# A change to a kernel

A Trainium2 kernel in Tile for eight cores. Each change is traced through the code before it is run; then its result is given, and at the end why.

## The inputs

From the reference program:

~~~python
kernel_name = 'mk_adaln_ffn_d1_seqx_r4_4a0a41'
~~~

The reference program's inputs, by name, type and shape, before any split over the cores:

~~~text
x: bfloat16 [2, 1024, 256]
cond_1024: bfloat16 [2, 256]
L0_cond_Wx: bfloat16 [256, 256]
L0_cond_Wh: bfloat16 [256, 256]
L0_cond_b: bfloat16 [256]
L0_ffn_gate_w: bfloat16 [8, 256]
L0_ffn_wg: bfloat16 [8, 1024, 256]
L0_ffn_wu: bfloat16 [8, 1024, 256]
L0_ffn_wd: bfloat16 [8, 256, 1024]
~~~

## The kernel

This version passes the check below. Parts that the changes do not touch are left out, as marked.

~~~python
import concourse.bass as bass
from concourse import mybir
from concourse.libnrt import (
    PhysicalAddress,
    get_dma_mask_from_physical,
    logical_to_physical_core_id,
)
from concourse.masks import make_identity
BF = mybir.dt.bfloat16
FH = mybir.dt.float16
F32 = mybir.dt.float32
ACT = mybir.ActivationFunctionType
OP = mybir.AluOpType
AX = mybir.AxisListType
L = 4
WARM = 18
STEPS = WARM + L
NG = -(-STEPS // L)
HALO = 32
TT = 128
XC = HALO + TT + L
MAX_DEFECT = 2.0 ** -8
CAP = 96
BIG = 256
NARM = 128
def input_shard_spec():
    return {}
class Jobs(list):
    t = None
def _peer(arm, rank):
    base = arm.logical - arm.logical % 8
    phys = logical_to_physical_core_id(base + rank, arm.node_id_4, trn_type="TRN2")
    legal = get_dma_mask_from_physical(int(arm) % 128, phys)
    return PhysicalAddress.from_phys(phys, node_id=arm.node_id_4), legal
def _pick(legal, first, n):
    out, k = 0, 0
    engines = [e for e in range(16) if legal >> e & 1]
    for i in range(n):
        out |= 1 << engines[(first + i) % len(engines)]
    return out
# ... lines 41 to 57 left out
ROWS = {
# ... lines 59 to 85 left out
def _dense_expert(tc, nc, d, er, hTs, wcol, acc, wn, wT, hidd, pa, wk, identb):
    for kind in range(2):
        nc.sync.dma_start(
            out=wn[kind][:], in_=d[kind][bass.ds(er, 1), :, :].rearrange("o (i p) h -> p (o i) h", p=128)
        )
    nc.sync.dma_start(
        out=wn[2][:], in_=d[2][bass.ds(er, 1), :, :].rearrange("o (t p) i -> p (o t) i", p=128)
    )
    for kind in range(3):
        for q in range(2):
            tpw = pa.tile([128, 1024], BF, name="tpwd", tag="A")
            for n in range(8):
                if kind < 2:
                    src_ = wn[kind][:, n, q * 128 : (q + 1) * 128]
                else:
                    it = q * 4 + n // 2
                    src_ = wn[2][:, n % 2, it * 128 : (it + 1) * 128]
                nc.tensor.transpose(tpw[:, n * 128 : (n + 1) * 128], src_, identb[:])
            nc.vector.tensor_copy(wT[kind][:, 0, q, :], tpw[:])
    wdT = wT[2][:, 0].rearrange("p q (i h) -> p (q i) h", h=256)
    for it in range(8):
        ps_ = []
        for kind in range(2):
            p_ = pa.tile([128, 256], F32, name="GU"[kind] + "d", tag="A")
            for k in range(2):
                nc.tensor.matmul(
                    p_[:], lhsT=wT[kind][:, 0, k, it * 128 : (it + 1) * 128], rhs=hTs[:, k, :],
                    start=(k == 0), stop=(k == 1),
                )
            ps_.append(p_)
        sgd = wk.tile([128, 256], BF, name="sgd")
        nc.scalar.activation(sgd[:], ps_[0][:], ACT.Silu)
        nc.vector.tensor_mul(hidd[:, it, :], ps_[1][:], sgd[:])
    for b in range(2):
        yp = pa.tile([128, 256], F32, name="ypd", tag="A")
        for it in range(8):
            nc.tensor.matmul(
                yp[:], lhsT=hidd[:, it, b * 128 : (b + 1) * 128], rhs=wdT[:, it, :],
                start=(it == 0), stop=(it == 7),
            )
        nc.vector.scalar_tensor_tensor(
            acc[:, b, :], yp[:], wcol(b), acc[:, b, :], op0=OP.mult, op1=OP.add
        )
def _exact(tc, nc, sb, pa, pb, wk, t, x, out, d, wn, wT, hidd):
    Wx, Wh, aug, gwTp, h0x, identb = t
    gwT = sb.tile([128, 2, 8], BF, name="gwTe")
# ... lines 132 to 134 left out
    Wh32 = sb.tile([128, 2, 256], F32, name="Wh32")
    nc.vector.tensor_copy(Wh32[:], Wh[:])
    hc = sb.tile([128, 2, 2], F32, name="hc")
    nc.vector.tensor_copy(hc[:], h0x[:, :, 32:34])
    io8 = sb.tile([128, 8], mybir.dt.int32, name="io8")
    nc.gpsimd.iota(io8[:], pattern=[[1, 8]], base=0, channel_multiplier=0)
    io8f = sb.tile([128, 8], F32, name="io8f")
    nc.vector.tensor_copy(io8f[:], io8[:])
    orow = sb.tile([1, 256], BF, name="orow")
    nc.vector.memset(orow[:], 1.0)
    xb = sb.tile([128, 2, 256], BF, name="xb")
    xTf = sb.tile([128, 2, 256], BF, name="xTf")
    XW = sb.tile([128, 2, 2, 128], F32, name="XW")
    hTf = sb.tile([128, 2, 2, 128], FH, name="hTf")
    m8f = sb.tile([128, 2, 8], F32, name="m8f")
    lsf = sb.tile([128, 2, 8], F32, name="lsf")
    ix = sb.tile([128, 2, 8], mybir.dt.uint32, name="ix")
    ixf = sb.tile([128, 2, 8], F32, name="ixf")
    pr = sb.tile([128, 2, 3], F32, name="pr")
    cw = sb.tile([128, 2, 8], F32, name="cw")
    one2 = sb.tile([128, 2, 8], F32, name="one2")
    acc = sb.tile([128, 2, 256], F32, name="acc2")
    ob = sb.tile([128, 2, 256], BF, name="ob")
    with tc.For_i(0, 8, 1) as i:
# ... lines 159 to 161 left out
        tp = pb.tile([128, 2, 256], BF, name="tpf", tag="B")
# ... lines 163 to 168 left out
        for m in range(2):
            ms = slice(m * 128, (m + 1) * 128)
            px = pa.tile([128, 256], F32, name="px", tag="A")
# ... lines 172 to 175 left out
        with tc.For_i(0, TT, 1) as tt:
            pz = pa.tile([128, 2, 2], F32, name="pz", tag="A")
# ... lines 178 to 183 left out
            z = wk.tile([128, 2, 2], F32, name="z")
# ... lines 185 to 187 left out
        lgf = pb.tile([128, 2, 8], F32, name="lgf", tag="B")
# ... lines 189 to 221 left out
def kernel(tc, ins, outs):
    nc = tc.nc
    E = mybir.EngineType
    with (
        tc.sbuf_pool(name="sb", bufs=1) as sb,
        tc.sbuf_pool(name="wk", bufs=3) as wk,
        tc.psum_pool(name="pa", bufs=4) as pa,
        tc.psum_pool(name="pb", bufs=4) as pb,
        tc.manual_schedule(engines={E.PE, E.Activation, E.DVE, E.SP}),
    ):
        _body(tc, nc, ins, outs[0], sb, wk, pa, pb)
def _body(tc, nc, ins, out, sb, wk, pa, pb):
    x, cond = ins["x"], ins["cond_1024"]
    Wx_d, Wh_d, b_d = ins["L0_cond_Wx"], ins["L0_cond_Wh"], ins["L0_cond_b"]
    gw_d, wg_d, wu_d, wd_d = (
        ins["L0_ffn_gate_w"],
        ins["L0_ffn_wg"],
        ins["L0_ffn_wu"],
        ins["L0_ffn_wd"],
    )
    recv = [sb.tile([128, 4, 2, CAP], FH, name=f"recv{e}") for e in range(2)]
    yrecv = [sb.tile([CAP, 4, 256], BF, name=f"yrecv{e}") for e in range(2)]
    obuf = [[sb.tile([128, 2, 256], BF, name=f"obuf{q}{b}") for b in range(2)] for q in range(4)]
    chkb = sb.tile([128, 8, 12], FH, name="chkb")
    xm = sb.tile([128, 2, 256], BF, name="xm")
    xh = sb.tile([HALO, 2, 256], BF, name="xh")
    Wx = sb.tile([128, 2, 256], BF, name="Wx")
    Wh = sb.tile([128, 2, 256], BF, name="Wh")
    aug = sb.tile([128, 256], BF, name="aug")
    dumb = sb.tile([128, 512], BF, name="dumb")
    warm = sb.tile([128, 1], F32, name="warm")
# ... lines 253 to 266 left out
    def warm_pe(n, w=512):
        for i in range(n):
            nc.tensor.matmul(dps[:, 0:w], lhsT=dumb[:, 0:128], rhs=dumb[:, 0:w], start=True, stop=True)
    dps = pb.tile([128, 512], F32, name="dps", tag="B")
    warm_pe(6)
    warm_pe(1, 384)
    identb = sb.tile([128, 128], BF, name="identb")
    make_identity(nc, identb[:])
    nc.gpsimd.dma_start(out=aug[0:1, :], in_=b_d[None, :])
    small = sb.tile([2, 256], BF, name="small")
    nc.gpsimd.dma_start(out=small[:], in_=cond[:, :])
    gw = sb.tile([8, 256], BF, name="gw")
# ... lines 279 to 281 left out
    for e in range(2):
        for kind, d in ((0, wg_d), (1, wu_d)):
            t = sb.tile([128, 8, 256], BF, name=f"wn{kind}{e}")
            nc.sync.dma_start(
                out=t[:],
                in_=d[bass.ds(j_s + e, 1), :, :].rearrange("o (i p) h -> p (o i) h", p=128),
            )
            wn[kind, e] = t
        t = sb.tile([128, 2, 1024], BF, name=f"wn2{e}")
        nc.sync.dma_start(
            out=t[:],
            in_=wd_d[bass.ds(j_s + e, 1), :, :].rearrange("o (t p) i -> p (o t) i", p=128),
        )
        wn[2, e] = t
    cm = sb.tile([128, 2, 8], F32, name="cm")
# ... lines 297 to 299 left out
    ind = sb.tile([128, 2, XC], BF, name="ind")
    nc.vector.memset(ind[:], 0.0)
    nc.vector.memset(ind[0:1, :, :], 1.0)
    h0x = sb.tile([128, 2, 128], BF, name="h0x")
    nc.gpsimd.memset(h0x[:], 0.0)
    pid_v = nc.vector.partition_id()
    masks = sb.tile([128, 2], F32, name="masks")
    nc.vector.tensor_copy(masks[:], cm[:, :, bass.ds(pid_v, 1)].rearrange("p a b -> p (a b)"))
    nc.vector.tensor_scalar(
        ind[0:1, :, 0:HALO], ind[0:1, :, 0:HALO], masks[0:1, 0:1], None, op0=OP.mult
    )
    nc.vector.tensor_scalar(
        ind[32:34, :, HALO], identb[32:34, 32:34], masks[32:34, 1:2], None, op0=OP.mult
    )
    tri = sb.tile([128, 128], BF, name="tri")
    nc.gpsimd.memset(tri[:], 1.0)
    nc.gpsimd.affine_select(
        out=tri[:], in_=tri[:], pattern=[[1, 128]], compare_op=OP.is_gt, fill=0.0,
        base=0, channel_multiplier=-1,
    )
    nc.gpsimd.affine_select(
        out=tri[:], in_=tri[:], pattern=[[1, 128]], compare_op=OP.not_equal, fill=-float(BIG),
        base=0, channel_multiplier=-1,
    )
    ones = sb.tile([128, 128], BF, name="ones")
    nc.gpsimd.memset(ones[:], 1.0)
    nc.gpsimd.memset(chkb[:], 0.0)
    iota_i = sb.tile([128, CAP, 4], mybir.dt.int32, name="iota_i")
    nc.gpsimd.iota(iota_i[:], pattern=[[1, CAP], [0, 4]], base=-BIG, channel_multiplier=0)
    iota1 = sb.tile([128, CAP, 4], BF, name="iota1")
    nc.gpsimd.tensor_copy(iota1[:], iota_i[:])
    for q in range(4):
        for b in range(2):
            nc.gpsimd.memset(obuf[q][b][:], 0.0)
    xT = sb.tile([128, 2, 2, XC], BF, name="xT")
    nc.gpsimd.memset(xT[:, :, :, HALO + TT :], 0.0)
    for k in range(2):
        tp = pb.tile([128, 2, TT], BF, name="tpx", tag="B")
        for b in range(2):
            nc.tensor.transpose(tp[:, b, :], xm[:, b, k * 128 : (k + 1) * 128], identb[:])
        nc.vector.tensor_copy(xT[:, k, :, HALO : HALO + TT], tp[:])
    tph = pb.tile([128, 2, 2, HALO], BF, name="tph", tag="B")
    for k in range(2):
        for b in range(2):
            nc.tensor.transpose(
                tph[:, k, b, :], xh[:, b, k * 128 : (k + 1) * 128], identb[0:HALO, 0:HALO]
            )
    nc.vector.tensor_scalar(xT[:, :, 0, 0:HALO], tph[:, :, 0, :], masks[:, 0:1], None, op0=OP.mult)
    nc.scalar.activation(xT[:, :, 1, 0:HALO], tph[:, :, 1, :], ACT.Copy, scale=masks[:, 0:1])
    tp0 = pb.tile([128, 2, 2], BF, name="tp0", tag="B")
    for k in range(2):
        nc.tensor.transpose(tp0[:, k, :], small[0:2, k * 128 : (k + 1) * 128], identb[0:2, 0:2])
    nc.vector.tensor_copy(h0x[:, :, 32:34], tp0[:])
    h0m = sb.tile([128, 2, 2], BF, name="h0m")
    nc.vector.tensor_scalar(h0m[:], tp0[:], masks[:, 1:2], None, op0=OP.mult)
    def prefill(g):
        ps = [pa.tile([128, 2, TT], F32, name="ps", tag="A") for b in range(2)]
        w0 = HALO - WARM + L * g
        jobs = []
        for b in range(2):
            for src_ in (0, 1, 2):
                for m in range(2):
                    ms = slice(m * 128, (m + 1) * 128)
                    if src_ < 2:
                        lhsT, rhs = Wx[:, src_, ms], xT[:, src_, b, w0 : w0 + TT]
                    else:
                        lhsT, rhs = aug[:, ms], ind[:, b, w0 : w0 + TT]
                    def job(o=ps[b][:, m, :], lhsT=lhsT, rhs=rhs, first=(src_ == 0 and m == 0)):
                        nc.tensor.matmul(o, lhsT=lhsT, rhs=rhs, start=first, stop=False, skip_group_check=True)
                    jobs.append(job)
        return ps, jobs
    X0 = HALO - WARM + 2 * L
    XW = sb.tile([128, 2, 2, TT + L * (NG - 3)], F32, name="XW")
    def input_part():
        jobs = Jobs()
        xw = XW.shape[-1]
        for b in range(2):
            for src_ in (0, 1, 2):
                for m in range(2):
                    def job(b=b, src_=src_, m=m):
                        if src_ == 0 and m == 0:
                            jobs.t = pb.tile([128, 2, xw], F32, name="psx", tag="B")
                        ms = slice(m * 128, (m + 1) * 128)
                        if src_ < 2:
                            lhsT, rhs = Wx[:, src_, ms], xT[:, src_, b, X0 : X0 + xw]
                        else:
                            lhsT, rhs = aug[:, ms], ind[:, b, X0 : X0 + xw]
                        nc.tensor.matmul(
                            jobs.t[:, m, :], lhsT=lhsT, rhs=rhs, start=(src_ == 0 and m == 0),
                            stop=(src_ == 2), skip_group_check=True,
                        )
                        if src_ == 2 and m == 1:
                            nc.vector.tensor_copy(XW[:, b], jobs.t[:])
                    jobs.append(job)
        return jobs
    def fill(g, b):
        t = pa.tile([128, 2, TT], F32, name="ps", tag="A")
        if g == 2:
            nc.tensor.matmul(
                t[:].rearrange("p m t -> p (m t)"), lhsT=dumb[:, 0:128], rhs=dumb[:, 0 : 2 * TT],
                start=True, stop=False, skip_group_check=True,
            )
        o = L * (g - 2)
        nc.vector.tensor_copy(t[:], XW[:, b, :, o : o + TT])
        return t
    def prefill0(b, s0, s1):
        t = pa.tile([128, 2, s1 - s0, TT // L], F32, name="ps0", tag="A")
        w0 = HALO - WARM
        for src_ in (0, 1, 2):
            for m in range(2):
                ms = slice(m * 128, (m + 1) * 128)
                if src_ < 2:
                    lhsT, rhs = Wx[:, src_, ms], xT[:, src_, b, w0 : w0 + TT]
                else:
                    lhsT, rhs = aug[:, ms], ind[:, b, w0 : w0 + TT]
                nc.tensor.matmul(
                    t[:, m], lhsT=lhsT,
                    rhs=rhs.rearrange("p (c s) -> p s c", s=L)[:, s0:s1, :],
                    start=(src_ == 0 and m == 0), stop=False, skip_group_check=True,
                )
        if s0 <= WARM % L < s1:
            for m in range(2):
                for k in range(2):
                    nc.tensor.matmul(
                        t[:, m, WARM % L - s0, WARM // L : WARM // L + 1],
                        lhsT=Wh[:, k, m * 128 : (m + 1) * 128],
                        rhs=h0m[:, k, b : b + 1], start=False, stop=False, skip_group_check=True,
                    )
        return [t[:, :, s, :] for s in range(s1 - s0)]
    def step_of(t, s):
        return t.rearrange("p m (c s) -> p m c s", s=L)[:, :, :, s]
    tpg = pb.tile([128, 2, 8], BF, name="tpg", tag="B")
    for k in range(2):
        nc.tensor.transpose(tpg[:, k, :], gw[:, k * 128 : (k + 1) * 128], identb[0:8, 0:8])
    warm_pe(1, 128)
    first = [prefill0(b, 0, 1) for b in range(2)]
    gwT = sb.tile([128, 2, 8], BF, name="gwT")
    nc.vector.tensor_copy(
        gwT[:].rearrange("p k (e j) -> p k e j", e=2), tpg[:].rearrange("p k (j e) -> p k e j", e=2)
    )
    identh = sb.tile([128, 128], FH, name="identh")
    nc.vector.tensor_copy(identh[:], identb[:])
    wT = [sb.tile([128, 2, 2, 1024], BF, name=f"wT{kind}") for kind in range(3)]
    wdT = wT[2][:].rearrange("p e q (i h) -> p e (q i) h", h=256)
    late = []
    def wprep():
        for e in range(2):
            for kind in range(3):
                for q in range(2):
                    pool, tag = (pa, "A") if late else (pb, "B")
                    tpw = pool.tile([128, 1024], BF, name="tpw", tag=tag)
                    for n in range(8):
                        if kind < 2:
                            src_ = wn[kind, e][:, n, q * 128 : (q + 1) * 128]
                        else:
                            it = q * 4 + n // 2
                            src_ = wn[2, e][:, n % 2, it * 128 : (it + 1) * 128]
                        nc.tensor.transpose(tpw[:, n * 128 : (n + 1) * 128], src_, identb[:])
                        if n == 7 and (e, kind, q) == (1, 2, 1):
                            nc.scalar.copy(wT[kind][:, e, q, :], tpw[:])
                        elif n == 7:
                            nc.vector.tensor_copy(wT[kind][:, e, q, :], tpw[:])
                        yield
    wp = wprep()
    def state_rows():
        aps = pb.tile([128, 256], F32, name="aps", tag="B")
        for k in range(2):
            nc.tensor.matmul(aps[:], lhsT=h0x[:, k, :], rhs=Wh[:, k, :], start=(k == 0), stop=(k == 1))
        nc.vector.tensor_copy(aug[32:34, :], aps[32:34, :])
    hT = [sb.tile([128, 2, TT], FH, name=f"hT{b}") for b in range(2)]
    hw = [sb.tile([128, 2, 32], FH, name=f"hw{b}") for b in range(2)]
    hs = [None, None]
    lg = th = None
    def route(b):
        for k in range(2):
            nc.tensor.matmul(
                lg[:, b, :], lhsT=hT[b][:, k, :], rhs=gwT[:, k, :],
                start=(b == 0 and k == 0), stop=(k == 1), skip_group_check=True,
            )
        for k in range(2):
            nc.tensor.transpose(th[:, b, k * 128 : (k + 1) * 128], hT[b][:, k, :], identh[:])
    for n in range(STEPS):
        g, s = divmod(n, L)
        if n == 1:
            nxt, jobs = prefill(1)
            jobs = iter(jobs + input_part())
        for b in range(2):
            pv = first[b][s] if g == 0 else step_of(ps[b][:], s)
            if n > 0:
                for m in range(2):
                    for k in range(2):
                        nc.tensor.matmul(
                            pv[:, m, :], lhsT=Wh[:, k, m * 128 : (m + 1) * 128],
                            rhs=hs[b][:, k, :], start=False, stop=(k == 1),
                            skip_group_check=True,
                        )
            if n == WARM - 1:
                hs[b] = hw[b][:]
            elif n < WARM:
                ht = wk.tile([128, 2, 32], FH, name=f"ht{b}")
                hs[b] = ht[:]
            else:
                hs[b] = step_of(hT[b][:], n - WARM)
            nc.scalar.activation(hs[b], pv, ACT.Tanh)
            half = 2 * n + b
            if n == STEPS - 1:
                if b == 0:
                    lg = pb.tile([128, 2, 8], F32, name="lg", tag="B")
                    th = pb.tile([128, 2, 256], FH, name="th", tag="B")
                    for _ in range(3):
                        next(wp, None)
                else:
                    route(0)
                    route(1)
                continue
            if half < 3:
                if half != 1:
                    first[half // 2] += prefill0(half // 2, 1, L)
                else:
                    warm_pe(1, 128)
                continue
            if half == 3:
                state_rows()
                continue
            if n < 6:
                for _ in range(3):
                    next(jobs)()
                continue
            for _ in range(3):
                next(wp, None)
        if 0 < g < NG - 1 and s == 2:
            nxt = [fill(g + 1, b) for b in range(2)]
        if s == L - 1:
            ps = nxt
    late.append(True)
    m8 = sb.tile([128, 2, 8], F32, name="m8")
    sel = sb.tile([128, 2, 8], BF, name="sel")
    for b in range(2):
        nc.vector.max(m8[:, b, :], lg[:, b, :])
        nc.vector.tensor_tensor(
            sel[:, b, :], lg[:, b, :], m8[:, b, 1:2].to_broadcast([128, 8]), op=OP.is_ge
        )
    cnt = pb.tile([128, 2, 8], F32, name="cnt", tag="B")
    nc.tensor.matmul(cnt[:, 0, :], lhsT=tri[:], rhs=sel[:, 0, :], start=True, stop=True, skip_group_check=True)
    nc.tensor.matmul(cnt[:, 1, :], lhsT=ones[:], rhs=sel[:, 0, :], start=False, stop=False, skip_group_check=True)
    nc.tensor.matmul(cnt[:, 1, :], lhsT=tri[:], rhs=sel[:, 1, :], start=False, stop=True, skip_group_check=True)
    htok = sb.tile([128, 2, 256], FH, name="htok")
    for b in range(2):
        nc.scalar.copy(htok[:, b, :], th[:, b, :])
    cnt16 = sb.tile([128, 2, 8], BF, name="cnt16")
    P = [sb.tile([128, 2, CAP, 4], BF, name=f"P{par}") for par in range(2)]
    disp = [sb.tile([128, 4, 2, CAP], FH, name=f"disp{par}") for par in range(2)]
    def spread(t, par, b):
        return t[:, b, None, 4 * par : 4 * par + 4].to_broadcast([128, CAP, 4])
    def one_hot(par, b):
        nc.vector.tensor_tensor(P[par][:, b], iota1[:], spread(cnt16, par, b), op=OP.is_equal)
    def dispatch(par):
        dps_ = [pa.tile([128, CAP, 4], F32, name="dp", tag="A") for k in range(2)]
        for b in range(2):
            for k in range(2):
                nc.tensor.matmul(
                    dps_[k][:].rearrange("p s j -> p (s j)"),
                    lhsT=htok[:, b, k * 128 : (k + 1) * 128],
                    rhs=P[par][:, b].rearrange("p s j -> p (s j)"),
                    start=(b == 0), stop=(b == 1),
                )
        nc.scalar.copy(disp[par][:, :, 0, :], dps_[0][:].rearrange("p s j -> p j s"))
        return lambda: nc.vector.tensor_copy(
            disp[par][:, :, 1, :], dps_[1][:].rearrange("p s j -> p j s")
        )
    nc.vector.tensor_copy(cnt16[:, 0, :], cnt[:, 0, :])
    one_hot(0, 0)
    nc.vector.tensor_copy(cnt16[:, 1, :], cnt[:, 1, :])
    one_hot(0, 1)
    tot = pb.tile([128, 8], F32, name="tot", tag="B")
    for b in range(2):
        nc.tensor.matmul(tot[:], lhsT=ones[:], rhs=sel[:, b, :], start=(b == 0), stop=(b == 1))
    evac = dispatch(0)
    one_hot(1, 0)
    over = sb.tile([1, 16], mybir.dt.int32, name="over")
    tmax = sb.tile([1, 1], F32, name="tmax")
    nc.vector.tensor_reduce(tmax[:], tot[0:1, :], axis=AX.X, op=OP.max)
    nc.vector.tensor_scalar(over[:, 8:9], tmax[:], float(CAP), None, op0=OP.is_gt)
    evac()
    one_hot(1, 1)
    for _ in wp:
        pass
    xr = sb.tile([128, 2, 256], F32, name="xr")
    nc.gpsimd.tensor_copy(xr[:], xm[:])
    dW = (wg_d, wu_d, wd_d)
    wnd = [sb.tile([128, 8, 256], BF, name="wnd0"), sb.tile([128, 8, 256], BF, name="wnd1"),
           sb.tile([128, 2, 1024], BF, name="wnd2")]
    wTd = [sb.tile([128, 1, 2, 1024], BF, name=f"wTd{kind}") for kind in range(3)]
    hidd = sb.tile([128, 8, 256], BF, name="hidd")
    any_over = nc.values_load(over[0:1, 8:9], min_val=0, max_val=1)
    with tc.If(any_over > 0):
        df = sb.tile([128, 2], F32, name="df")
        nc.vector.tensor_sub(df[:], m8[:, :, 0], m8[:, :, 1])
        nc.scalar.activation(df[:], df[:], ACT.Tanh, scale=0.5)
        wf = sb.tile([128, 2], F32, name="wf")
        nc.vector.tensor_scalar(wf[:], df[:], -0.5, 0.5, op0=OP.mult, op1=OP.add)
        wl = sb.tile([128, 2, 8], F32, name="wl")
        nc.vector.tensor_tensor(
            wl[:], lg[:], m8[:, :, 0:1].to_broadcast([128, 2, 8]), op=OP.is_ge
        )
        for b in range(2):
            nc.vector.tensor_scalar(wl[:, b, :], wl[:, b, :], df[:, b : b + 1], None, op0=OP.mult)
            nc.vector.scalar_tensor_tensor(
                wl[:, b, :], sel[:, b, :], wf[:, b : b + 1], wl[:, b, :], op0=OP.mult, op1=OP.add
            )
        nc.vector.scalar_tensor_tensor(
            wl[:], cnt[:], float(CAP - BIG), wl[:], op0=OP.is_ge, op1=OP.mult
        )
        by_e = lambda t: t.rearrange("p (e j) -> p j e", e=2)
        wle = sb.tile([128, 2, 4, 2], F32, name="wle")
        for b in range(2):
            nc.vector.tensor_copy(wle[:, b], by_e(wl[:, b, :]))
        nc.vector.tensor_scalar(
            over[:, 0:8].rearrange("p (j e) -> p j e", e=2), by_e(tot[0:1, :]), float(CAP), None, op0=OP.is_gt
        )
        hTc = sb.tile([128, 2, 2 * TT], FH, name="hTc")
        for b in range(2):
            nc.vector.tensor_copy(hTc[:, :, b * TT : (b + 1) * TT], hT[b][:])
        with tc.For_i(0, 8, 1) as eo:
            this = nc.values_load(over[0:1, bass.ds(eo, 1)], min_val=0, max_val=1)
            with tc.If(this > 0):
                _dense_expert(
                    tc, nc, dW, eo, hTc[:],
                    lambda b: wle[:, b].rearrange("p j e -> p (j e)")[:, bass.ds(eo, 1)],
                    xr, wnd, wTd, hidd, pa, wk, identb,
                )
    dispatch(1)()
    is1 = sb.tile([128, 2, 8], F32, name="is1")
    dl = sb.tile([128, 2], F32, name="dl")
    th1 = sb.tile([128, 2], F32, name="th1")
    w2 = sb.tile([128, 2], F32, name="w2")
    wt = sb.tile([128, 2, 8], F32, name="wt")
    wtb = sb.tile([128, 2, 8], BF, name="wtb")
    nc.vector.tensor_sub(dl[:], m8[:, :, 0], m8[:, :, 1])
    nc.scalar.activation(th1[:], dl[:], ACT.Tanh, scale=0.5)
    def weigh(n):
        if n == 0:
            nc.vector.tensor_tensor(
                is1[:], lg[:], m8[:, :, 0:1].to_broadcast([128, 2, 8]), op=OP.is_ge
            )
            nc.vector.tensor_scalar(w2[:], th1[:], -0.5, 0.5, op0=OP.mult, op1=OP.add)
        elif n == 1:
            for b in range(2):
                nc.vector.tensor_scalar(
                    wt[:, b, :], is1[:, b, :], th1[:, b : b + 1], None, op0=OP.mult
                )
        elif n == 2:
            for b in range(2):
                nc.vector.scalar_tensor_tensor(
                    wtb[:, b, :], sel[:, b, :], w2[:, b : b + 1], wt[:, b, :], op0=OP.mult, op1=OP.add
                )
    Pw = [sb.tile([128, 2, CAP, 4], BF, name=f"Pw{par}") for par in range(2)]
    PT = [sb.tile([CAP, 4, 2, TT], BF, name=f"PT{par}") for par in range(2)]
    def combine_weights(par, b):
        nc.vector.tensor_tensor(Pw[par][:, b], P[par][:, b], spread(wtb, par, b), op=OP.mult)
    def combine_matrix(par):
        for h in range(2):
            tpp = pb.tile([CAP, 2, 2, TT], BF, name="tpp", tag="B")
            for j in range(2):
                for b in range(2):
                    nc.tensor.transpose(tpp[:, j, b, :], Pw[par][:, b, :, 2 * h + j], identb[:])
            if h == 0:
                nc.scalar.copy(PT[par][:, 0:2], tpp[:])
            else:
                nc.vector.tensor_copy(PT[par][:, 2:4], tpp[:])
    groups = [list(range(8))]
    with tc.collective(
        replica_groups=groups,
        shared_outs=[t[:] for t in recv + yrecv + sum(obuf, []) + [chkb]],
        sems=14,
    ) as cc:
        s_d0, s_d1, s_y0, s_y1, s_c, s_done, *s_o = cc.sems
        for par, s_d in ((0, s_d0), (1, s_d1)):
            _die_exchange(
                tc, cc, s_d, s_done,
                lambda r, par=par: recv[par][:, r].rearrange("p k s -> p (k s)"),
                lambda j, par=par: disp[par][:, j].rearrange("p k s -> p (k s)"),
            )
        N = 4 * CAP
        hid = [sb.tile([128, 8, N], BF, name=f"hid{e}") for e in range(2)]
        def gate_up(e, it):
            G = pa.tile([128, N], F32, name="G", tag="A")
            U = pa.tile([128, N], F32, name="U", tag="A")
            for kind, ps_ in ((0, G), (1, U)):
                for k in range(2):
                    nc.tensor.matmul(
                        ps_[:], lhsT=wT[kind][:, e, k, it * 128 : (it + 1) * 128],
                        rhs=recv[e][:, :, k, :], start=(k == 0), stop=(k == 1),
                    )
            sg = wk.tile([128, N], BF, name="sg")
            nc.scalar.activation(sg[:], G[:], ACT.Silu)
            nc.vector.tensor_mul(hid[e][:, it, :], U[:], sg[:])
        def down(e, t):
            yp = pb.tile([128, 256], F32, name="yp", tag="B")
            for it in range(8):
                nc.tensor.matmul(
                    yp[:], lhsT=hid[e][:, it, t * 128 : (t + 1) * 128], rhs=wdT[:, e, it, :],
                    start=(it == 0), stop=(it == 7),
                )
            nc.scalar.copy(ysend[e][:, t, :], yp[:])
        def give_back(e, sem, to):
            _return_rows(
                tc, cc, sem, s_done,
                lambda r, q0, rows, e=e: yrecv[e][q0 : q0 + rows, r, :],
                lambda t, p0, rows, e=e: ysend[e][p0 : p0 + rows, t, :],
                to=to,
            )
        ysend = [sb.tile([128, 3, 256], BF, name=f"ysend{e}") for e in range(2)]
        dd = sb.tile([128, 2, 2, 31], F32, name="dd")
        chk = sb.tile([128, 12], FH, name="chk")
        last = [step_of(hT[b][:], L - 1) for b in range(2)]
        def check(n):
            if n == 0:
                for b in range(2):
                    nc.gpsimd.tensor_sub(dd[:, :, b, :], hw[b][:, :, 1:], last[b][:, :, 0:31])
                nc.vector.tensor_tensor(chk[:, 1:3], m8[:, :, 1], m8[:, :, 2], op=OP.is_equal)
            elif n == 1:
                nc.vector.tensor_reduce(
                    chk[:, 0:1], dd[:], axis=AX.XYZ, op=OP.max, apply_absolute_value=True
                )
                nc.gpsimd.memset(chk[:, 3:4], 0.0)
            elif n == 2:
                for b in range(2):
                    nc.gpsimd.tensor_copy(chk[:, 4 + 2 * b : 6 + 2 * b], hw[b][:, :, 0])
                    nc.gpsimd.tensor_copy(chk[:, 8 + 2 * b : 10 + 2 * b], last[b][:, :, 31])
            else:
                for arm in tc.SwitchCoreId([mybir.EngineType.Pool], n=NARM):
                    me = arm.logical % 8
                    pa0, legal = _peer(arm, 0)
                    tr = [
                        bass.RemoteDMATransfer(
                            dma_engine_mask=_pick(legal, 0, 4),
                            srcs=[bass.Src(chk[:])],
                            dsts=[bass.Dst(chkb[:, me], rid=pa0.rid, pnc=pa0.pnc, write_sem=s_c.sem)],
                        )
                    ]
                    cc.remote_dma_fused(tr, local_sem=s_done)
                    if me == 0:
                        cc.wait_inc(s_c, 32, acquire=[chkb[:]])
        bd = sb.tile([128, 7, 4], F32, name="bd")
        fl = sb.tile([128, 2], F32, name="fl")
        okb = sb.tile([128, 1], BF, name="okb")
        bad = sb.tile([1, 1], mybir.dt.int32, name="bad")
        def verdict(n):
            if n == 0:
                nc.gpsimd.tensor_sub(bd[:], chkb[:, 1:8, 4:8], chkb[:, 0:7, 8:12])
                nc.vector.tensor_reduce(
                    fl[:, 0:1], bd[:], axis=AX.XY, op=OP.max, apply_absolute_value=True
                )
            elif n == 1:
                nc.vector.tensor_reduce(fl[:, 1:2], chkb[:, :, 0:3], axis=AX.XY, op=OP.max)
            elif n == 2:
                nc.vector.tensor_max(fl[:, 0:1], fl[:, 0:1], fl[:, 1:2])
                nc.vector.tensor_scalar(okb[:], fl[:, 0:1], MAX_DEFECT, None, op0=OP.is_le)
            else:
                okn = pb.tile([1, 1], F32, name="okn", tag="B")
                nc.tensor.matmul(okn[:], lhsT=okb[:], rhs=ones[:, 0:1], start=True, stop=True)
                nc.vector.tensor_scalar(bad[:], okn[:], 127.5, None, op0=OP.is_lt)
        cc.wait_inc(s_d0, 16, acquire=[recv[0][:]])
        for it in range(8):
            gate_up(0, it)
            weigh(it)
            if it >= 4:
                check(it - 4)
            if it == 3:
                for n in range(4):
                    combine_weights(n // 2, n % 2)
        cc.wait_inc(s_d1, 16, acquire=[recv[1][:]])
        gate_up(1, 0)
        down(0, 0)
        combine_matrix(0)
        down(0, 1)
        for it in range(1, 8):
            gate_up(1, it)
            if 3 <= it < 6:
                verdict(it - 3)
        down(0, 2)
        verdict(3)
# ... lines 783 to 787 left out
        give_back(1, s_y1, (2, 3))
        combine_matrix(1)
        ops = [pb.tile([128, 256], F32, name="op_", tag="B") for b in range(2)]
        cc.wait_inc(s_y0, 16, acquire=[yrecv[0][:]])
        for e in range(2):
            if e == 1:
                cc.wait_inc(s_y1, 32, acquire=[yrecv[1][:]])
            for b in range(2):
                for j in range(4):
                    nc.tensor.matmul(
                        ops[b][:], lhsT=PT[e][:, j, b, :], rhs=yrecv[e][:, j, :],
                        start=(e == 0 and j == 0), stop=(e == 1 and j == 3),
                    )
        osend = [sb.tile([128, 256], BF, name=f"osend{b}") for b in range(2)]
        for b in range(2):
            nc.vector.tensor_add(osend[b][:], ops[b][:], xr[:, b, :])
        for b in range(2):
            for arm in tc.SwitchCoreId([mybir.EngineType.Pool], n=NARM):
                me = arm.logical % 8
                pa0, legal = _peer(arm, 0)
# ... lines 808 to 837 left out
~~~

## The check

Each version is built for the chip and then run in the instruction-level simulator with its race detector on. The run must end, and the outputs must be finite and agree with the reference within bounds. A version can fail by a data race, a semaphore race, a deadlock, NaN or inf, wrong values, a read of memory that it has not written, or a refusal by the build. The simulator fills memory that was never written with NaN and refuses most reads of bytes that still belong to an earlier tile. Tile gives a tile its slot at its first write; tiles of one tag take their slots in the order in which the code first writes them, while other ready work may be reordered; a deadlock over slots is found when the kernel is built.

## Change 1, to the kernel above

~~~diff
--- before.py
+++ after.py
@@ -311,6 +311,8 @@
     nc.vector.tensor_scalar(
         ind[32:34, :, HALO], identb[32:34, 32:34], masks[32:34, 1:2], None, op0=OP.mult
     )
+    xT = sb.tile([128, 2, 2, XC], BF, name="xT")
+    nc.gpsimd.memset(xT[:, :, :, HALO + TT :], 0.0)
     tri = sb.tile([128, 128], BF, name="tri")
     nc.gpsimd.memset(tri[:], 1.0)
     nc.gpsimd.affine_select(
@@ -331,8 +333,6 @@
     for q in range(4):
         for b in range(2):
             nc.gpsimd.memset(obuf[q][b][:], 0.0)
-    xT = sb.tile([128, 2, 2, XC], BF, name="xT")
-    nc.gpsimd.memset(xT[:, :, :, HALO + TT :], 0.0)
     for k in range(2):
         tp = pb.tile([128, 2, TT], BF, name="tpx", tag="B")
         for b in range(2):
@@ -392,16 +392,17 @@
                             nc.vector.tensor_copy(XW[:, b], jobs.t[:])
                     jobs.append(job)
         return jobs
-    def fill(g, b):
+    def bank(b, mark):
         t = pa.tile([128, 2, TT], F32, name="ps", tag="A")
-        if g == 2:
+        if mark:
             nc.tensor.matmul(
                 t[:].rearrange("p m t -> p (m t)"), lhsT=dumb[:, 0:128], rhs=dumb[:, 0 : 2 * TT],
                 start=True, stop=False, skip_group_check=True,
             )
+        return t
+    def fill(t, g, b):
         o = L * (g - 2)
         nc.vector.tensor_copy(t[:], XW[:, b, :, o : o + TT])
-        return t
     def prefill0(b, s0, s1):
         t = pa.tile([128, 2, s1 - s0, TT // L], F32, name="ps0", tag="A")
         w0 = HALO - WARM
@@ -469,12 +470,13 @@
     hT = [sb.tile([128, 2, TT], FH, name=f"hT{b}") for b in range(2)]
     hw = [sb.tile([128, 2, 32], FH, name=f"hw{b}") for b in range(2)]
     hs = [None, None]
-    lg = th = None
+    later = []
+    lg = [None, None]
     def route(b):
+        lg[b] = pb.tile([128, 8], F32, name=f"lg{b}", tag="B")
         for k in range(2):
             nc.tensor.matmul(
-                lg[:, b, :], lhsT=hT[b][:, k, :], rhs=gwT[:, k, :],
-                start=(b == 0 and k == 0), stop=(k == 1), skip_group_check=True,
+                lg[b][:], lhsT=hT[b][:, k, :], rhs=gwT[:, k, :], start=(k == 0), stop=(k == 1),
             )
         for k in range(2):
             nc.tensor.transpose(th[:, b, k * 128 : (k + 1) * 128], hT[b][:, k, :], identh[:])
@@ -504,12 +506,13 @@
             half = 2 * n + b
             if n == STEPS - 1:
                 if b == 0:
-                    lg = pb.tile([128, 2, 8], F32, name="lg", tag="B")
-                    th = pb.tile([128, 2, 256], FH, name="th", tag="B")
+                    th = pa.tile([128, 2, 256], FH, name="th", tag="A")
                     for _ in range(3):
                         next(wp, None)
                 else:
                     route(0)
+                    for _ in range(2):
+                        next(wp, None)
                     route(1)
                 continue
             if half < 3:
@@ -521,31 +524,49 @@
             if half == 3:
                 state_rows()
                 continue
+            if n == 5:
+                later.append(bank(b, True))
             if n < 6:
                 for _ in range(3):
                     next(jobs)()
                 continue
             for _ in range(3):
                 next(wp, None)
-        if 0 < g < NG - 1 and s == 2:
-            nxt = [fill(g + 1, b) for b in range(2)]
+        if n == 6:
+            nxt = later
+            for b in range(2):
+                fill(nxt[b], 2, b)
+        elif 1 < g < NG - 1 and s == 0:
+            nxt = [bank(b, False) for b in range(2)]
+            for b in range(2):
+                fill(nxt[b], g + 1, b)
         if s == L - 1:
             ps = nxt
     late.append(True)
     m8 = sb.tile([128, 2, 8], F32, name="m8")
     sel = sb.tile([128, 2, 8], BF, name="sel")
     for b in range(2):
-        nc.vector.max(m8[:, b, :], lg[:, b, :])
+        nc.vector.max(m8[:, b, :], lg[b][:])
         nc.vector.tensor_tensor(
-            sel[:, b, :], lg[:, b, :], m8[:, b, 1:2].to_broadcast([128, 8]), op=OP.is_ge
+            sel[:, b, :], lg[b][:], m8[:, b, 1:2].to_broadcast([128, 8]), op=OP.is_ge
         )
-    cnt = pb.tile([128, 2, 8], F32, name="cnt", tag="B")
-    nc.tensor.matmul(cnt[:, 0, :], lhsT=tri[:], rhs=sel[:, 0, :], start=True, stop=True, skip_group_check=True)
-    nc.tensor.matmul(cnt[:, 1, :], lhsT=ones[:], rhs=sel[:, 0, :], start=False, stop=False, skip_group_check=True)
-    nc.tensor.matmul(cnt[:, 1, :], lhsT=tri[:], rhs=sel[:, 1, :], start=False, stop=True, skip_group_check=True)
+    dl = sb.tile([128, 2], F32, name="dl")
+    nc.gpsimd.tensor_sub(dl[:], m8[:, :, 0], m8[:, :, 1])
+    def warm_in(t, n, w):
+        for _ in range(n):
+            nc.tensor.matmul(t[:, 0:w], lhsT=dumb[:, 0:128], rhs=dumb[:, 0:w], start=True, stop=True)
+    cnt = [pb.tile([128, 8], F32, name=f"cnt{b}", tag="B") for b in range(2)]
+    nc.tensor.matmul(cnt[0][:], lhsT=tri[:], rhs=sel[:, 0, :], start=True, stop=True)
+    nc.tensor.matmul(cnt[1][:], lhsT=ones[:], rhs=sel[:, 0, :], start=True, stop=False)
+    nc.tensor.matmul(cnt[1][:], lhsT=tri[:], rhs=sel[:, 1, :], start=False, stop=True)
+    tot = pa.tile([128, 8], F32, name="tot", tag="A")
+    for b in range(2):
+        nc.tensor.matmul(tot[:], lhsT=ones[:], rhs=sel[:, b, :], start=(b == 0), stop=(b == 1))
     htok = sb.tile([128, 2, 256], FH, name="htok")
     for b in range(2):
         nc.scalar.copy(htok[:, b, :], th[:, b, :])
+    th1 = sb.tile([128, 2], F32, name="th1")
+    nc.scalar.activation(th1[:], dl[:], ACT.Tanh, scale=0.5)
     cnt16 = sb.tile([128, 2, 8], BF, name="cnt16")
     P = [sb.tile([128, 2, CAP, 4], BF, name=f"P{par}") for par in range(2)]
     disp = [sb.tile([128, 4, 2, CAP], FH, name=f"disp{par}") for par in range(2)]
@@ -553,8 +574,9 @@
         return t[:, b, None, 4 * par : 4 * par + 4].to_broadcast([128, CAP, 4])
     def one_hot(par, b):
         nc.vector.tensor_tensor(P[par][:, b], iota1[:], spread(cnt16, par, b), op=OP.is_equal)
-    def dispatch(par):
+    def dispatch(par, warm):
         dps_ = [pa.tile([128, CAP, 4], F32, name="dp", tag="A") for k in range(2)]
+        warm_in(dps_[0][:].rearrange("p s j -> p (s j)"), warm, 4 * CAP)
         for b in range(2):
             for k in range(2):
                 nc.tensor.matmul(
@@ -563,96 +585,39 @@
                     rhs=P[par][:, b].rearrange("p s j -> p (s j)"),
                     start=(b == 0), stop=(b == 1),
                 )
-        nc.scalar.copy(disp[par][:, :, 0, :], dps_[0][:].rearrange("p s j -> p j s"))
-        return lambda: nc.vector.tensor_copy(
-            disp[par][:, :, 1, :], dps_[1][:].rearrange("p s j -> p j s")
-        )
-    nc.vector.tensor_copy(cnt16[:, 0, :], cnt[:, 0, :])
+        return dps_
+    def evacuate(par, dps_):
+        for k, n in ((0, 2), (1, 3)):
+            v = dps_[k][:].rearrange("p s j -> p j s")
+            nc.scalar.copy(disp[par][:, 0:n, k, :], v[:, 0:n, :])
+            nc.vector.tensor_copy(disp[par][:, n:4, k, :], v[:, n:4, :])
+    nc.vector.tensor_copy(cnt16[:, 0, :], cnt[0][:])
     one_hot(0, 0)
-    nc.vector.tensor_copy(cnt16[:, 1, :], cnt[:, 1, :])
+    nc.vector.tensor_copy(cnt16[:, 1, :], cnt[1][:])
     one_hot(0, 1)
-    tot = pb.tile([128, 8], F32, name="tot", tag="B")
-    for b in range(2):
-        nc.tensor.matmul(tot[:], lhsT=ones[:], rhs=sel[:, b, :], start=(b == 0), stop=(b == 1))
-    evac = dispatch(0)
+    over = sb.tile([1, 16], mybir.dt.int32, name="over")
+    nc.vector.tensor_scalar(
+        over[:, 0:8].rearrange("p (j e) -> p e j", e=2), tot[0:1, :].rearrange("p (e j) -> p e j", e=2),
+        float(CAP), None, op0=OP.is_gt,
+    )
+    nc.vector.tensor_reduce(over[:, 8:9], over[:, 0:8], axis=AX.X, op=OP.max)
     one_hot(1, 0)
-    over = sb.tile([1, 16], mybir.dt.int32, name="over")
-    tmax = sb.tile([1, 1], F32, name="tmax")
-    nc.vector.tensor_reduce(tmax[:], tot[0:1, :], axis=AX.X, op=OP.max)
-    nc.vector.tensor_scalar(over[:, 8:9], tmax[:], float(CAP), None, op0=OP.is_gt)
-    evac()
     one_hot(1, 1)
-    for _ in wp:
-        pass
-    xr = sb.tile([128, 2, 256], F32, name="xr")
-    nc.gpsimd.tensor_copy(xr[:], xm[:])
-    dW = (wg_d, wu_d, wd_d)
-    wnd = [sb.tile([128, 8, 256], BF, name="wnd0"), sb.tile([128, 8, 256], BF, name="wnd1"),
-           sb.tile([128, 2, 1024], BF, name="wnd2")]
-    wTd = [sb.tile([128, 1, 2, 1024], BF, name=f"wTd{kind}") for kind in range(3)]
-    hidd = sb.tile([128, 8, 256], BF, name="hidd")
-    any_over = nc.values_load(over[0:1, 8:9], min_val=0, max_val=1)
-    with tc.If(any_over > 0):
-        df = sb.tile([128, 2], F32, name="df")
-        nc.vector.tensor_sub(df[:], m8[:, :, 0], m8[:, :, 1])
-        nc.scalar.activation(df[:], df[:], ACT.Tanh, scale=0.5)
-        wf = sb.tile([128, 2], F32, name="wf")
-        nc.vector.tensor_scalar(wf[:], df[:], -0.5, 0.5, op0=OP.mult, op1=OP.add)
-        wl = sb.tile([128, 2, 8], F32, name="wl")
-        nc.vector.tensor_tensor(
-            wl[:], lg[:], m8[:, :, 0:1].to_broadcast([128, 2, 8]), op=OP.is_ge
-        )
-        for b in range(2):
-            nc.vector.tensor_scalar(wl[:, b, :], wl[:, b, :], df[:, b : b + 1], None, op0=OP.mult)
-            nc.vector.scalar_tensor_tensor(
-                wl[:, b, :], sel[:, b, :], wf[:, b : b + 1], wl[:, b, :], op0=OP.mult, op1=OP.add
-            )
-        nc.vector.scalar_tensor_tensor(
-            wl[:], cnt[:], float(CAP - BIG), wl[:], op0=OP.is_ge, op1=OP.mult
-        )
-        by_e = lambda t: t.rearrange("p (e j) -> p j e", e=2)
-        wle = sb.tile([128, 2, 4, 2], F32, name="wle")
-        for b in range(2):
-            nc.vector.tensor_copy(wle[:, b], by_e(wl[:, b, :]))
-        nc.vector.tensor_scalar(
-            over[:, 0:8].rearrange("p (j e) -> p j e", e=2), by_e(tot[0:1, :]), float(CAP), None, op0=OP.is_gt
-        )
-        hTc = sb.tile([128, 2, 2 * TT], FH, name="hTc")
-        for b in range(2):
-            nc.vector.tensor_copy(hTc[:, :, b * TT : (b + 1) * TT], hT[b][:])
-        with tc.For_i(0, 8, 1) as eo:
-            this = nc.values_load(over[0:1, bass.ds(eo, 1)], min_val=0, max_val=1)
-            with tc.If(this > 0):
-                _dense_expert(
-                    tc, nc, dW, eo, hTc[:],
-                    lambda b: wle[:, b].rearrange("p j e -> p (j e)")[:, bass.ds(eo, 1)],
-                    xr, wnd, wTd, hidd, pa, wk, identb,
-                )
-    dispatch(1)()
+    dp0 = dispatch(0, 2)
+    evacuate(0, dp0)
     is1 = sb.tile([128, 2, 8], F32, name="is1")
-    dl = sb.tile([128, 2], F32, name="dl")
-    th1 = sb.tile([128, 2], F32, name="th1")
     w2 = sb.tile([128, 2], F32, name="w2")
     wt = sb.tile([128, 2, 8], F32, name="wt")
     wtb = sb.tile([128, 2, 8], BF, name="wtb")
-    nc.vector.tensor_sub(dl[:], m8[:, :, 0], m8[:, :, 1])
-    nc.scalar.activation(th1[:], dl[:], ACT.Tanh, scale=0.5)
-    def weigh(n):
-        if n == 0:
-            nc.vector.tensor_tensor(
-                is1[:], lg[:], m8[:, :, 0:1].to_broadcast([128, 2, 8]), op=OP.is_ge
-            )
-            nc.vector.tensor_scalar(w2[:], th1[:], -0.5, 0.5, op0=OP.mult, op1=OP.add)
-        elif n == 1:
-            for b in range(2):
-                nc.vector.tensor_scalar(
-                    wt[:, b, :], is1[:, b, :], th1[:, b : b + 1], None, op0=OP.mult
-                )
-        elif n == 2:
-            for b in range(2):
-                nc.vector.scalar_tensor_tensor(
-                    wtb[:, b, :], sel[:, b, :], w2[:, b : b + 1], wt[:, b, :], op0=OP.mult, op1=OP.add
-                )
+    for b in range(2):
+        nc.vector.tensor_tensor(
+            is1[:, b, :], lg[b][:], m8[:, b, 0:1].to_broadcast([128, 8]), op=OP.is_ge
+        )
+    nc.vector.tensor_scalar(w2[:], th1[:], -0.5, 0.5, op0=OP.mult, op1=OP.add)
+    nc.vector.tensor_tensor(is1[:], is1[:], th1[:, :, None].to_broadcast([128, 2, 8]), op=OP.mult)
+    nc.vector.tensor_tensor(wt[:], sel[:], w2[:, :, None].to_broadcast([128, 2, 8]), op=OP.mult)
+    nc.vector.tensor_tensor(wt[:], wt[:], is1[:], op=OP.add)
+    nc.vector.tensor_copy(wtb[:], wt[:])
     Pw = [sb.tile([128, 2, CAP, 4], BF, name=f"Pw{par}") for par in range(2)]
     PT = [sb.tile([CAP, 4, 2, TT], BF, name=f"PT{par}") for par in range(2)]
     def combine_weights(par, b):
@@ -667,6 +632,42 @@
                 nc.scalar.copy(PT[par][:, 0:2], tpp[:])
             else:
                 nc.vector.tensor_copy(PT[par][:, 2:4], tpp[:])
+    combine_weights(0, 0)
+    combine_weights(0, 1)
+    dp1 = dispatch(1, 1)
+    evacuate(1, dp1)
+    for _ in wp:
+        pass
+    combine_matrix(0)
+    xr = sb.tile([128, 2, 256], F32, name="xr")
+    nc.gpsimd.tensor_copy(xr[:], xm[:])
+    dW = (wg_d, wu_d, wd_d)
+    wnd = [sb.tile([128, 8, 256], BF, name="wnd0"), sb.tile([128, 8, 256], BF, name="wnd1"),
+           sb.tile([128, 2, 1024], BF, name="wnd2")]
+    wTd = [sb.tile([128, 1, 2, 1024], BF, name=f"wTd{kind}") for kind in range(3)]
+    hidd = sb.tile([128, 8, 256], BF, name="hidd")
+    any_over = nc.values_load(over[0:1, 8:9], min_val=0, max_val=1)
+    with tc.If(any_over > 0):
+        wl = sb.tile([128, 2, 8], F32, name="wl")
+        for b in range(2):
+            nc.vector.scalar_tensor_tensor(
+                wl[:, b, :], cnt[b][:], float(CAP - BIG), wt[:, b, :], op0=OP.is_ge, op1=OP.mult
+            )
+        by_e = lambda t: t.rearrange("p (e j) -> p j e", e=2)
+        wle = sb.tile([128, 2, 4, 2], F32, name="wle")
+        for b in range(2):
+            nc.vector.tensor_copy(wle[:, b], by_e(wl[:, b, :]))
+        hTc = sb.tile([128, 2, 2 * TT], FH, name="hTc")
+        for b in range(2):
+            nc.vector.tensor_copy(hTc[:, :, b * TT : (b + 1) * TT], hT[b][:])
+        with tc.For_i(0, 8, 1) as eo:
+            this = nc.values_load(over[0:1, bass.ds(eo, 1)], min_val=0, max_val=1)
+            with tc.If(this > 0):
+                _dense_expert(
+                    tc, nc, dW, eo, hTc[:],
+                    lambda b: wle[:, b].rearrange("p j e -> p (j e)")[:, bass.ds(eo, 1)],
+                    xr, wnd, wTd, hidd, pa, wk, identb,
+                )
     groups = [list(range(8))]
     with tc.collective(
         replica_groups=groups,
@@ -763,16 +764,13 @@
         cc.wait_inc(s_d0, 16, acquire=[recv[0][:]])
         for it in range(8):
             gate_up(0, it)
-            weigh(it)
             if it >= 4:
                 check(it - 4)
-            if it == 3:
-                for n in range(4):
-                    combine_weights(n // 2, n % 2)
+            if it in (2, 3):
+                combine_weights(1, it - 2)
         cc.wait_inc(s_d1, 16, acquire=[recv[1][:]])
         gate_up(1, 0)
         down(0, 0)
-        combine_matrix(0)
         down(0, 1)
         for it in range(1, 8):
             gate_up(1, it)
~~~

### Trace

1. Hunks in order.
- `xT` and its Pool memset move ahead of `tri`; SBUF only.
- `fill` splits into `bank(b, mark)` (pa, tag A) and `fill(t, g, b)` (a DVE copy from `XW`).
- `lg` becomes two pb tiles `lg0`, `lg1` (tag B), allocated in `route`; each is its own group.
- `th` moves from pb to pa. Two extra `next(wp, None)` calls go between the routes.
- Banks are marked at `n == 5` and filled at `n == 6`; later groups are filled at `s == 0`.
- `cnt` becomes two pb tiles; `tot` moves to pa and is issued earlier; `dl` goes to Pool; `th1` is hoisted.
- `dispatch` takes warm matmuls and returns its tiles; `evacuate` splits each copy over ACT and DVE.
- `over` is built outside the `If`; `tmax` goes.
- `is1`, `w2`, `wt`, `wtb` are computed before the collective; `weigh` goes.
- `combine_weights(0, *)`, `dispatch(1, 1)`, the `wp` flush and `combine_matrix(0)` move ahead of the `If`.
- In the collective, `combine_weights(1, it - 2)` runs at `it` 2 and 3.

2. `xT` move. The memset covers columns 160 to 163. The other writers (`tensor_copy` of `tp`, and the halo `tensor_scalar` and `activation`) touch columns 0 to 159 and come after. All readers are later still. Nothing changes but Pool order.

3. pa slots in the recurrence. NG = ceil(22/4) = 6. The two `ps0` tiles with s0=0 are dead after n=0. The two with s 1..3 are dead after n=3. `prefill(1)` first writes at halves 4 and 6, into the first two slots. At n=5 the pa tiles alive are the two of group 1, so `later.append(bank(b, True))` takes the two freed after n=3. That makes four of four, and the wait is on ACT reads of n=3, earlier in order.

4. Is `XW` complete when `fill` reads it at n=6? Jobs number 12 + 12 = 24; halves 4 to 11 run three each, so job 23, which copies `XW[:, 1]`, runs at n=5, b=1. The fill at n=6 follows.

5. Do unmarked banks still have their written bits? Filling g=3 at n=8 needs the slots of group 1, freed after n=7; group 1's prefill wrote all 256 columns. g=4 at n=12 takes the marked slots of group 2, and g=5 at n=16 those of group 3. The Trainium skill's PSUM page states that VectorE writes neither set nor clear the bits, so accumulation adds to the copied data. No start flag hits these banks in between.

6. Handover of `ps`. At n=7 `ps = later`; `nxt` is replaced at n=8, 12, 16 and taken at n=11, 15, 19. For g=5 the offset is 12 and 12+128 = 140, exactly the width of `XW`. The recurrence holds.

7. How far has `wp` advanced when the loop ends? It yields 2 * 3 * 2 * 8 = 96 times. Halves of n=6..20 give 15 * 2 * 3 = 90. At n=21, b=0 gives 3 (93), and the new code gives 2 more (95). One transpose, the 96th, is left. The twelfth `tpw` holds transposes 89 to 96, so its first write is at n=20, when `late` is empty; its pool is pb, tag B. Its only reader, `nc.scalar.copy(wT[kind][:, e, q, :], tpw[:])`, comes at n == 7 of that tile, hence only in `for _ in wp: pass`. That tile is alive until the flush.

8. pb tiles after that, in write order: `tpw` (twelfth), `lg0`, `lg1`, `cnt0`, `cnt1`. The pool has `bufs=4`. Which of the first four can be released before `cnt1` is first written by `nc.tensor.matmul(cnt[1][:], lhsT=ones[:], rhs=sel[:, 0, :], start=True, stop=False)`?
- `lg0`, `lg1`: last read by `is1[:, b, :], lg[b][:]` on DVE, after `dispatch(0, 2)` and `evacuate(0, dp0)`.
- `cnt0`: last read by `wl[:, b, :], cnt[b][:]` inside the `If`.
- `tpw`: released after the flush's ACT copy, which needs the 96th transpose on PE.

9. Can the `lg` release come first? On DVE the order is `cnt16[:, 1, :]` from `cnt[1][:]`, `one_hot(0, 1)`, and only later `is1`. The DVE copy needs `cnt1` written, `cnt1` needs the slot, and the slot needs `is1`, behind the copy in DVE order. There is also a data path: `evacuate(0, dp0)` depends on `dispatch(0)`, which reads `P[0][:, 1]`, built from `cnt[1]`. This path is a cycle.

10. Can `tpw` go first? The 96th transpose has no data dependence on `cnt`; only order keeps it back. `tc.manual_schedule(engines={E.PE, E.Activation, E.DVE, E.SP})` names PE and Activation, so these streams are read as kept in code order. In that order PE meets `cnt1`, `tot`, `dispatch(0)`, `dispatch(1)` and then transpose 96; ACT meets `th1` and the evacuations before the last copy. PE would be stopped at `cnt1`, and the transpose that frees `tpw` stands behind it. `cnt0` is released only after the `If`, later yet. All four candidates stand behind `cnt1`.

11. Does the same count fit the earlier version? There pb held `tpw`, `lg`, `th`, `cnt`: four. `tot` then took the slot of `th`, freed by the two `htok` copies on ACT, which wait only on `th`. It fits. The change moves `th` out (minus one) but splits `lg` and `cnt` (plus two), giving five.

12. Is an older pb tile a sixth, or could one of the five be smaller? Each PSUM tile pads to a bank, so nothing packs. The eleventh `tpw` ended at transpose 88, `psx` and `aps` are long released, and `dps` is last written at half 1. Five is the exact number.

13. pa in the tail: `th`, `tot`, two `dp`: four. `dp1` takes slots freed by `htok` and the `over` compare. No trouble there.

14. New operands. Pool's `tensor_sub` on `m8` is SBUF only. `over` reads `tot[0:1, :]` with DVE, permuted (e j) to the same order as before, and reduces with max, giving 0 or 1. `wt = sel*w2 + is1*th1` matches the former weights, and `wl` in the `If` masks the same value. `warm_in` writes 384 columns with `start=True`, and the real group restarts the bank. `combine_weights(0, *)` and `wtb` are written before use; `combine_weights(1, 0)` and `(1, 1)` precede `combine_matrix(1)`. `_die_exchange`, `_return_rows` and part of `_exact` are not printed and not touched.

15. Weighing. The arithmetic, accumulation bits and pa slots hold. The one fault is five pb tiles alive over four slots: `cnt1` waits for a release that lies behind it on PE, ACT or DVE. It would be met on every run, at the build, before any value is computed. The remaining doubt is whether the scheduler could draw transpose 96 and its copy forward despite the manual order. The forecast is a deadlock over slots.

Verdict before the run: it deadlocks (chance of passing: 7 in 100).

### Result

The version deadlocked.

~~~text
concourse.bass_interp.DeadlockException: Deadlock detected!
Tile cnt1_716 (needed by I-718, InstMatmult from kernel.py::560) is waiting for a slot of tag 'B' of pool 'pb' (bufs=4); all of that tag's slots are held by cnt0_715, lg0_695, lg1_702, tpw_678.
If the tiles on a line above must be live at the same time, raise bufs= for their tag or give some of them another tag.
Core 0, ins I-719, InstMatmult from kernel.py::561 deadlocked waiting for instruction I-718, InstMatmult from kernel.py::560 to start in instruction I-719
Core 0, ins I-721, InstMatmult from kernel.py::564 deadlocked waiting for instruction I-719, InstMatmult from kernel.py::561 to start in instruction I-721
Core 0, ins I-722, InstMatmult from kernel.py::564 deadlocked waiting for instruction I-721, InstMatmult from kernel.py::564 to start in instruction I-722
Core 0, ins I-735, InstTensorCopy from kernel.py::596 deadlocked waiting for instruction I-719, InstMatmult from kernel.py::561 to complete in instruction I-735
Core 0, ins I-736, InstTensorTensor from kernel.py::576 deadlocked waiting for instruction I-735, InstTensorCopy from kernel.py::596 to complete in instruction I-736
Core 0, ins I-738, InstTensorScalarPtr from kernel.py::599 deadlocked waiting for instruction I-722, InstMatmult from kernel.py::564 to complete in instruction I-738
Core 0, ins I-738, InstTensorScalarPtr from kernel.py::599 deadlocked waiting for instruction I-736, InstTensorTensor from kernel.py::576 to start in instruction I-738
Core 0, ins I-739, InstTensorReduce from kernel.py::603 deadlocked waiting for instruction I-738, InstTensorScalarPtr from kernel.py::599 to complete in instruction I-739
Core 0, ins I-740, InstTensorTensor from kernel.py::576 deadlocked waiting for instruction I-739, InstTensorReduce from kernel.py::603 to start in instruction I-740
Core 0, ins I-741, InstTensorTensor from kernel.py::576 deadlocked waiting for instructi
~~~

## Trying a fix

Steps 7, 8 and 10 found it: `cnt1_716` lacks a slot beside `cnt0_715`, `lg0_695`, `lg1_702`, `tpw_678`. Only `tpw` can be finished without `cnt`; `range(2)` between the routes stops at transpose 95. A third call supplies transpose 96 and its ACT copy before `cnt`.

~~~diff
--- before.py
+++ after.py
@@ -512,5 +512,5 @@
                 else:
                     route(0)
-                    for _ in range(2):
+                    for _ in range(3):
                         next(wp, None)
                     route(1)
~~~

93 + 3 = 96 transposes, and the ACT copy is issued in the same call, so `tpw` is released and `cnt1` is the fourth live tile. The two `tpp` tiles then take the slots of `lg0` and `lg1`, freed by `is1`, while both `cnt` tiles stay until the `If`. The later flush does nothing. The risk left is a second fault in the reordered tail, such as the integer reduce into `over`; no printed line shows one. Chance of passing: 86 in 100.

The patched version passed the check.

The run confirms that one more call ahead of `cnt` makes tag B fit and that no second fault stood behind it; the patched version was not run on a chip. It cures the fault and gives up the transpose and copy left for the flush. "Only `tpw` can be finished without `cnt`" is false: the `is1` compares read `lg` and `m8` alone, so moving them ahead of the `cnt` matmuls is another place to mend.

## Why change 1 failed

A tile takes its slot at its first write, and a slot comes free only after the last access to the tile that holds it. In a stream kept in code order, the accesses that free a slot must therefore not stand behind the write that waits for it. The rule comes from Tile's slot allocation together with `tc.manual_schedule`.

Before the change, one `lg` and one `cnt` beside `th` and the open `tpw` made four tiles, and `tot` took the slot of `th`, which the `htok` copies freed without needing `cnt`.

On a chip. The build stops while the instructions are being ordered, so no program exists and nothing reaches a chip.

The trace in hindsight. Steps 7, 8 and 10 decided it, and they hold: five tag-B tiles over four slots, the four holders that the message lists, and the last transpose behind the waiting matmul. Step 9 is right about the DVE order, but its data path does not reach `is1`, which reads neither `cnt` nor anything that `evacuate` writes; that part of the cycle is one of order alone. Step 1 is wrong on one point that does not bear on the verdict: the `wp` flush stood ahead of the `If` before the change too, and the change puts it behind `dispatch(1, 1)`. The doubt of step 15 is settled: transpose 96 and its copy were not drawn forward. The patched version passed with the `pa` slots, the written bits and the new operands of steps 3 to 6, 13 and 14 in place.

To carry over. When a change adds a live tile to a tag, as here by splitting one PSUM tile into two, list every tile of that tag still awaiting its last reader at the first write of the new one, including a tile left half-finished by a generator, and compare the count with `bufs`. Where the count exceeds `bufs`, check that enough of the releases can run without waiting for that write, whether through the engines' code order or through data.
